# A change to a kernel

A Trainium2 kernel in Tile for eight cores. Each change is traced through the code before it is run; then its result is given, and at the end why.

## The inputs

From the reference program:

~~~python
kernel_name = 'mk_prb_d1_jaxref_r8_18aa20'
~~~

The reference program's inputs, by name, type and shape, before any split over the cores:

~~~text
L0_attn_x: bfloat16 [2, 1024, 256]
L0_attn_wq_down: bfloat16 [256, 192]
L0_attn_wq_nope: bfloat16 [192, 2048]
L0_attn_wq_rope: bfloat16 [192, 1024]
L0_attn_wkv_down: bfloat16 [256, 64]
L0_attn_wv_up: bfloat16 [64, 3072]
L0_attn_wk_nope: bfloat16 [64, 2048]
L0_attn_wk_rope: bfloat16 [64, 1024]
L0_attn_wo: bfloat16 [3072, 256]
L0_ffn_gate_w: bfloat16 [32, 256]
L0_ffn_w_gate_proj: bfloat16 [32, 96, 256]
L0_ffn_w_up_proj: bfloat16 [32, 96, 256]
L0_ffn_w_down_proj: bfloat16 [32, 256, 96]
~~~

## The kernel

This version passes the check below.

~~~python
import numpy as np
import ml_dtypes
import concourse.bass as bass
import concourse.tile as tile
from concourse import mybir
from concourse.kernels.custom_comms.mesh import tile_mesh_allgather_device, tile_mesh_alltoall_device
BF = mybir.dt.bfloat16
F32 = mybir.dt.float32
ACT = mybir.ActivationFunctionType
ALU = mybir.AluOpType
AX = mybir.AxisListType
ET = mybir.EngineType
G4 = ("core_b", "hbm")
CORES = [list(range(8))]
def input_shard_spec():
    return {
        "L0_attn_x": ("core_a", None, None),
        "L0_attn_wq_nope": (None, G4),
        "L0_attn_wq_rope": (None, G4),
        "L0_attn_wv_up": (None, G4),
        "L0_attn_wk_nope": (None, G4),
        "L0_attn_wk_rope": (None, G4),
        "L0_attn_wo": (G4, None),
        "L0_ffn_w_gate_proj": (G4, None, None),
        "L0_ffn_w_up_proj": (G4, None, None),
        "L0_ffn_w_down_proj": (G4, None, None),
    }
def _tables():
    inv = 1.0 / 10000.0 ** (np.arange(0, 64, 2, dtype=np.float32) / np.float32(64))
    fr = np.outer(np.arange(1024, dtype=np.float32), inv).astype(np.float32)
    c = np.cos(fr).T
    s = np.sin(fr).T
    cos = np.concatenate([c, c, c, c], 0)
    sin = np.concatenate([-s, s, -s, s], 0)
    return cos.astype(ml_dtypes.bfloat16), sin.astype(ml_dtypes.bfloat16)
def _consts():
    k = np.zeros((128, 288), np.float32)
    k[:, 0:128] = np.eye(128)
    k[:, 128:256] = 0.25 * np.eye(128)
    for r in range(8):
        for p in range(16):
            k[r * 16 + p, 256 + (r // 4) * 16 + p] = 1.0
    return k.astype(ml_dtypes.bfloat16)
def kernel(tc, ins, outs):
    nc = tc.nc
    out = outs[0]
    x = ins["L0_attn_x"]
    SCALE = 1.0 / 192.0**0.5
    RLO, RHI = 1e-30, 1e25
    cos_np, sin_np = _tables()
    cos_d = nc.inline_tensor(cos_np, name="ropecos")
    sin_d = nc.inline_tensor(sin_np, name="ropesin")
    k_d = nc.inline_tensor(_consts(), name="kconsts")
    with (
        tc.tile_pool(name="cst", bufs=1) as cp,
        tc.tile_pool(name="wrk", bufs=3) as wp,
        tc.tile_pool(name="pss", bufs=2, space=bass.MemoryType.PSUM) as psS,
        tc.tile_pool(name="psa", bufs=2, space=bass.MemoryType.PSUM) as psA,
        tc.tile_pool(name="psb", bufs=2, space=bass.MemoryType.PSUM) as psB,
        nc.allow_non_contiguous_dma(reason="weight layouts"),
    ):
        def big():
            return psS.tile([128, 1024], F32, name="s")
        def pa(dt=F32):
            return psA.tile([128, 512 if dt == F32 else 1024], dt, name="a")
        def pb(dt=F32):
            return psB.tile([128, 512 if dt == F32 else 1024], dt, name="b")
        xs = cp.tile([128, 8, 256], BF, name="xs")
        xv = x[0].rearrange("(j p) c -> p j c", p=128)
        nc.sync.dma_start(out=xs[:, 0:4, :], in_=xv[:, 0:4, :])
        nc.sync.dma_start(out=xs[:, 4:8, :], in_=xv[:, 4:8, :])
        kc = cp.tile([128, 288], BF, name="kc")
        nc.scalar.dma_start(out=kc[:], in_=k_d[:, :])
        ident = kc[:, 0:128]
        qident = kc[:, 128:256]
        sel = kc[:, 256:288]
        wqd = cp.tile([128, 2, 192], BF, name="wqd")
        nc.scalar.dma_start(out=wqd[:], in_=ins["L0_attn_wq_down"].rearrange("(h c) r -> c h r", c=128))
        wkn = cp.tile([64, 512], BF, name="wkn")
        nc.gpsimd.dma_start(out=wkn[:], in_=ins["L0_attn_wk_nope"][:, :])
        gw = cp.tile([32, 256], BF, name="gw")
        nc.gpsimd.dma_start(out=gw[:], in_=ins["L0_ffn_gate_w"][:, :])
        wqn = cp.tile([96, 2, 512], BF, name="wqn")
        nc.scalar.dma_start(out=wqn[:], in_=ins["L0_attn_wq_nope"].rearrange("(h r) n -> r h n", r=96))
        wg = cp.tile([128, 6, 256], BF, name="wg")
        wu = cp.tile([128, 6, 256], BF, name="wu")
        nc.sync.dma_start(out=wg[:], in_=ins["L0_ffn_w_gate_proj"].rearrange("e i c -> (e i) c").rearrange("(p k) c -> p k c", k=6))
        wqr = cp.tile([96, 2, 256], BF, name="wqr")
        nc.sync.dma_start(out=wqr[:], in_=ins["L0_attn_wq_rope"].rearrange("(h r) n -> r h n", r=96))
        wkvd = cp.tile([128, 2, 2, 64], BF, name="wkvd")
        nc.sync.dma_start(out=wkvd[:, :, 0, :], in_=ins["L0_attn_wkv_down"].rearrange("(h c) r -> c h r", c=128))
        wkr = cp.tile([64, 256], BF, name="wkr")
        nc.gpsimd.dma_start(out=wkr[:], in_=ins["L0_attn_wk_rope"][:, :])
        nc.sync.dma_start(out=wu[:], in_=ins["L0_ffn_w_up_proj"].rearrange("e i c -> (e i) c").rearrange("(p k) c -> p k c", k=6))
        cosT = cp.tile([128, 1024], BF, name="cosT")
        sinT = cp.tile([128, 1024], BF, name="sinT")
        nc.sync.dma_start(out=cosT[:], in_=cos_d[:, :])
        nc.sync.dma_start(out=sinT[:], in_=sin_d[:, :])
        wd = cp.tile([128, 2, 8, 96], BF, name="wd")
        for hh in range(2):
            nc.sync.dma_start(out=wd[:, hh, :, :], in_=ins["L0_ffn_w_down_proj"][:, hh * 128:(hh + 1) * 128, :].rearrange("e c i -> c e i"))
        wvu = cp.tile([64, 768], BF, name="wvu")
        nc.gpsimd.dma_start(out=wvu[:], in_=ins["L0_attn_wv_up"][:, :])
        wo = cp.tile([96, 8, 256], BF, name="wo")
        nc.sync.dma_start(out=wo[:], in_=ins["L0_attn_wo"].rearrange("(n d) c -> d n c", d=96))
        eps = cp.tile([128, 8], F32, name="eps")
        nc.gpsimd.memset(eps[:], 1e-5)
        mhalf = cp.tile([128, 8], F32, name="mhalf")
        nc.gpsimd.memset(mhalf[:], -0.5)
        va = cp.tile([128, 8, 65], BF, name="va")
        nc.gpsimd.memset(va[:, :, 64:65], 1.0)
        pid = nc.vector.partition_id()
        loc0 = nc.vector.snap((pid % 4) * 8)
        st = cp.tile([128, 8, 6], F32, name="st")
        mv = cp.tile([128, 8, 2], F32, name="mv")
        rstd = cp.tile([128, 8], F32, name="rstd")
        nbias = cp.tile([128, 8], F32, name="nbias")
        xn = cp.tile([128, 8, 256], BF, name="xn")
        xnT = cp.tile([128, 2, 1024], BF, name="xnT")
        wqdT = cp.tile([96, 2, 256], BF, name="wqdT")
        gwT = cp.tile([128, 2, 32], BF, name="gwT")
        wknT = cp.tile([128, 4, 64], BF, name="wknT")
        chT = cp.tile([128, 4, 256], BF, name="chT")
        bq = cp.tile([128, 2, 2, 2, 64], BF, name="bq")
        wqrP = cp.tile([128, 2, 256], BF, name="wqrP")
        wkrP = cp.tile([64, 4, 2, 32], BF, name="wkrP")
        wkrS = cp.tile([64, 2, 2, 32], BF, name="wkrS")
        wqrS = cp.tile([128, 2, 128], BF, name="wqrS")
        wgT = cp.tile([128, 6, 2, 2, 128], BF, name="wgT")
        wgTf = wgT[:].rearrange("p a b k e -> p (a b k) e")
        wdT = cp.tile([128, 6, 256], BF, name="wdT")
        wvT = cp.tile([96, 2, 4, 64], BF, name="wvT")
        wvo = cp.tile([128, 2, 256], BF, name="wvo")
        latT = cp.tile([128, 1024], BF, name="latT")
        KT = cp.tile([128, 4, 1024], BF, name="KT")
        QT = cp.tile([128, 4, 1024], BF, name="QT")
        hT = cp.tile([128, 6, 1024], BF, name="hT")
        wexp = cp.tile([128, 1024], BF, name="wexp")
        vcopy = lambda o, i: nc.vector.tensor_copy(out=o, in_=i)
        acopy = lambda o, i: nc.scalar.copy(o, i)
        with tc.manual_schedule(engines={ET.PE, ET.Activation, ET.Pool, ET.DVE}):
            def bn(j):
                nc.vector.bn_stats(out=st[:, j, :], in_=xs[:, j, :])
            def ag(j):
                nc.vector.bn_aggr(out=mv[:, j, :], in_=st[:, j, :])
            def rs_(hf):
                sl = slice(4 * hf, 4 * hf + 4)
                nc.gpsimd.tensor_tensor(out=rstd[:, sl], in0=mv[:, sl, 1], in1=eps[:, sl], op=ALU.add)
                nc.gpsimd.tensor_tensor(out=rstd[:, sl], in0=rstd[:, sl], in1=mhalf[:, sl], op=ALU.pow)
            def xtrans(hf, ev):
                pt = pa(BF)
                for ch in range(2):
                    for jj in range(4):
                        nc.tensor.transpose(pt[:, ch * 512 + jj * 128: ch * 512 + (jj + 1) * 128], xn[:, 4 * hf + jj, ch * 128:(ch + 1) * 128], ident)
                ev(xnT[:, :, hf * 512:(hf + 1) * 512], pt[:].rearrange("p (a b) -> p a b", a=2))
            blocks = [(w, ch, k) for k in range(6) for w in range(2) for ch in range(2)]
            def wtrans(n0, ev):
                pt = pb(BF)
                for n in range(8):
                    w, ch, k = blocks[n0 + n]
                    nc.tensor.transpose(pt[:, n * 128:(n + 1) * 128], (wg, wu)[w][:, k, ch * 128:(ch + 1) * 128], ident)
                ev(wgTf[:, n0:n0 + 8, :], pt[:].rearrange("p (a b) -> p a b", a=8))
            def wdtrans(k0, nk, ev):
                pt = pb(BF)
                for k in range(nk):
                    for hh in range(2):
                        nc.tensor.transpose(pt[:, k * 256 + hh * 128:k * 256 + (hh + 1) * 128], wd[:, hh, :, :].rearrange("p e (i k) -> p (e i) k", k=6)[:, :, k0 + k], ident)
                ev(wdT[:, k0:k0 + nk, :], pt[:, 0:nk * 256].rearrange("p (a b) -> p a b", a=nk))
            junk = cp.tile([128, 512], BF, name="junk")
            nc.vector.memset(junk[:], 0.0)
            pj = big()
            for i in range(9):
                nc.tensor.matmul(pj[:, 0:512], junk[:, 0:128], junk[:], start=True, stop=True)
            bn(0)
            bn(1)
            for j in range(2, 8):
                ag(j - 2)
                bn(j)
                if j == 5:
                    rs_(0)
            ag(6)
            ag(7)
            rs_(1)
            nc.gpsimd.tensor_copy(out=wkvd[:, :, 1, :], in_=wkvd[:, :, 0, :])
            for j in range(2):
                wv_ = wkr[:].rearrange("p (h f j) -> p h f j", h=4, j=2)[:, :, :, j]
                nc.gpsimd.tensor_copy(out=wkrP[:, :, j, :], in_=wv_)
                nc.gpsimd.tensor_copy(out=wkrS[:, :, 1 - j, :], in_=wv_[:, 0:2, :])
            ptw = pb(BF)
            for ch in range(2):
                for q in range(2):
                    nc.tensor.transpose(ptw[0:96, (q * 2 + ch) * 128:(q * 2 + ch + 1) * 128], wqd[:, ch, q * 96:(q + 1) * 96], ident)
            acopy(wqdT[:].rearrange("p a b -> p (a b)"), ptw[0:96, 0:512])
            ptn = pa(BF)
            for h in range(4):
                nc.tensor.transpose(ptn[:, h * 64: (h + 1) * 64], wkn[:, h * 128:(h + 1) * 128], ident[0:64, 0:64])
            for ch in range(2):
                nc.tensor.transpose(ptn[:, 256 + ch * 32: 256 + ch * 32 + 32], gw[:, ch * 128:(ch + 1) * 128], ident[0:32, 0:32])
            acopy(wknT[:].rearrange("p a b -> p (a b)"), ptn[:, 0:256])
            acopy(gwT[:].rearrange("p a b -> p (a b)"), ptn[:, 256:320])
            for hf in range(2):
                for j in range(4 * hf, 4 * hf + 4):
                    nc.vector.tensor_scalar(xn[:, j, :], xs[:, j, :], mv[:, j, 0:1], rstd[:, j:j + 1], ALU.subtract, ALU.mult)
            pc = big()
            for h in range(4):
                for q in range(2):
                    nc.tensor.matmul(pc[:, h * 256:(h + 1) * 256], wqn[:, q, h * 128:(h + 1) * 128], wqdT[:, q, :], start=q == 0, stop=q == 1)
            acopy(chT[:], pc[:].rearrange("p (a b) -> p a b", a=4))
            xtrans(0, acopy)
            xtrans(1, vcopy)
            pr = pb()
            for ch in range(2):
                for q in range(2):
                    nc.tensor.matmul(pr[:, ch * 256:(ch + 1) * 256], wqdT[:, q, ch * 128:(ch + 1) * 128], wqr[:, q, :], start=q == 0, stop=q == 1)
            for j in range(2):
                acopy(wqrP[:].rearrange("p a (h j f) -> p (a h) j f", h=4, j=2)[:, :, j, :],
                      pr[:].rearrange("p (ah f j) -> p ah f j", ah=8, j=2)[:, :, :, j])
                vcopy(wqrS[:].rearrange("p a (h j f) -> p a h j f", h=2, j=2)[:, :, :, 1 - j, :],
                      pr[:].rearrange("p (a h f j) -> p a h f j", a=2, h=4, j=2)[:, :, 0:2, :, j])
        with tc.manual_schedule(engines={ET.Pool}):
            pb_ = pa()
            for h in range(4):
                for ch in range(2):
                    o = ch * 256 + (h // 2) * 128 + (1 - h % 2) * 64
                    nc.tensor.matmul(pb_[:, o:o + 64], chT[:, h, ch * 128:(ch + 1) * 128], wknT[:, h, :], start=True, stop=True)
            def unit(u):
                J, k = 1 - u // 6, u % 6
                js = slice(J * 512, (J + 1) * 512)
                pg = pa()
                pu = pb()
                for ch in range(2):
                    nc.tensor.matmul(pg[:], wgT[:, k, 0, ch, :], xnT[:, ch, js], start=ch == 0, stop=ch == 1)
                for ch in range(2):
                    nc.tensor.matmul(pu[:], wgT[:, k, 1, ch, :], xnT[:, ch, js], start=ch == 0, stop=ch == 1)
                th = wp.tile([128, 512], F32, name="th", bufs=3)
                sg = wp.tile([128, 512], BF, name="sg", bufs=3)
                uw = wp.tile([128, 512], BF, name="uw", bufs=8)
                nc.scalar.activation(th[:], pg[:], ACT.Tanh, scale=0.5)
                nc.vector.scalar_tensor_tensor(out=sg[:], in0=th[:], scalar=1.0, in1=pg[:], op0=ALU.add, op1=ALU.mult)
                nc.vector.tensor_tensor(out=uw[:], in0=pu[:], in1=sg[:], op=ALU.mult)
                (nc.vector if u > 9 else nc.gpsimd).tensor_tensor(out=hT[:, k, js], in0=uw[:], in1=wexp[:, js], op=ALU.mult)
            pk = big()
            pl = pa()
            for J in range(2):
                for ch in range(2):
                    nc.tensor.matmul(pk[:, J * 512:(J + 1) * 512], wkvd[:, ch, :, :].rearrange("p a b -> p (a b)"), xnT[:, ch, J * 512:(J + 1) * 512], start=ch == 0, stop=ch == 1)
            for j in range(8):
                for ch in range(2):
                    nc.tensor.matmul(pl[:, j * 32:(j + 1) * 32], xnT[:, ch, j * 128:(j + 1) * 128], gwT[:, ch, :], start=ch == 0, stop=ch == 1)
            wtrans(0, acopy)
            lg = cp.tile([128, 8, 32], F32, name="lg")
            vcopy(lg[:].rearrange("p a b -> p (a b)"), pl[:, 0:256])
            acopy(latT[:], pk[:])
            acopy(bq[:].rearrange("p a b c d -> p (a b c d)"), pb_[:])
            ropes = {}
            def rope_start(which, pair, t2eng=None):
                pp = big()
                for J in range(2):
                    o = pp[:, J * 512:(J + 1) * 512]
                    if which == "k":
                        nc.tensor.matmul(o, wkrP[:, 2 * pair:2 * pair + 2, :, :].rearrange("p a b c -> p (a b c)"), latT[0:64, J * 512:(J + 1) * 512], start=True, stop=True)
                    else:
                        for ch in range(2):
                            nc.tensor.matmul(o, wqrP[:, ch, pair * 128:(pair + 1) * 128], xnT[:, ch, J * 512:(J + 1) * 512], start=ch == 0, stop=ch == 1)
                raw = wp.tile([128, 1024], BF, name="raw")
                acopy(raw[:], pp[:])
                sw = wp.tile([128, 1024], BF, name="sw")
                for a in range(4 if pair else 0):
                    b = a ^ 1
                    nc.sync.dma_start(out=sw[b * 32:(b + 1) * 32, :], in_=raw[a * 32:(a + 1) * 32, :])
                t2 = wp.tile([128, 1024], BF, name="t2")
                ropes[which, pair] = (raw, sw, t2)
            def rope_sw(which):
                pp = big()
                for J in range(2):
                    o = pp[:, J * 512:(J + 1) * 512]
                    if which == "k":
                        nc.tensor.matmul(o, wkrS[:].rearrange("p a b c -> p (a b c)"), latT[0:64, J * 512:(J + 1) * 512], start=True, stop=True)
                    else:
                        for ch in range(2):
                            nc.tensor.matmul(o, wqrS[:, ch, :], xnT[:, ch, J * 512:(J + 1) * 512], start=ch == 0, stop=ch == 1)
                raw, sw, t2 = ropes[which, 0]
                ropes[which, 0] = (raw, pp, t2)
            def rope_t2(which, pair, eng):
                raw, sw, t2 = ropes[which, pair]
                eng.tensor_tensor(out=t2[:], in0=sw[:], in1=sinT[:], op=ALU.mult)
            def rope_mul(which, pair):
                raw, sw, t2 = ropes[which, pair]
                t1 = wp.tile([128, 1024], BF, name="t1")
                nc.vector.tensor_tensor(out=t1[:], in0=raw[:], in1=cosT[:], op=ALU.mult)
                ropes[which, pair] = (t1, sw, t2)
            def rope_end(which, pair):
                dst = KT if which == "k" else QT
                t1, sw, t2 = ropes[which, pair]
                for q in range(2):
                    s = slice(q * 64, (q + 1) * 64)
                    nc.vector.tensor_tensor(out=dst[s, 2 * pair + q, :], in0=t1[s, :], in1=t2[s, :], op=ALU.add)
            def qabs(pair):
                pp = big()
                for J in range(2):
                    for ch in range(2):
                        nc.tensor.matmul(pp[:, J * 512:(J + 1) * 512], bq[:, ch, pair, :, :].rearrange("p a b -> p (a b)"), xnT[:, ch, J * 512:(J + 1) * 512], start=ch == 0, stop=ch == 1)
                acopy(QT[64:128, 2 * pair, :], pp[64:128, :])
                acopy(QT[0:64, 2 * pair + 1, :], pp[0:64, :])
            def latcopy(h, eng):
                lo = 64 if h % 2 == 0 else 0
                eng.tensor_copy(out=KT[lo:lo + 64, h, :], in_=latT[lo:lo + 64, :])
            top = cp.tile([128, 8, 8], F32, name="top")
            for j in range(8):
                nc.vector.max(out=top[:, j, :], in_=lg[:, j, :])
            lgl = cp.tile([128, 8, 8], F32, name="lgl")
            vcopy(lgl[:], lg[:, :, bass.ds(loc0, 8)])
            dt_ = cp.tile([128, 8, 16], F32, name="dt_")
            mx = top[:, :, 0:1].broadcast_to([128, 8, 8])
            nc.vector.tensor_tensor(out=dt_[:, :, 0:8], in0=top[:], in1=mx, op=ALU.subtract)
            nc.vector.tensor_tensor(out=dt_[:, :, 8:16], in0=lgl[:], in1=mx, op=ALU.subtract)
            ex = cp.tile([128, 8, 16], F32, name="ex")
            nc.scalar.activation(ex[:], dt_[:], ACT.Exp)
            rope_start("q", 0)
            rope_sw("q")
            msk = cp.tile([128, 8, 8], F32, name="msk")
            nc.vector.tensor_tensor(out=msk[:], in0=lgl[:], in1=top[:, :, 7:8].broadcast_to([128, 8, 8]), op=ALU.is_ge)
            latcopy(0, nc.vector)
            sm = cp.tile([128, 8], F32, name="sm")
            nc.vector.tensor_reduce(out=sm[:], in_=ex[:, :, 0:8], axis=AX.X, op=ALU.add)
            nc.vector.tensor_tensor(out=msk[:], in0=msk[:], in1=ex[:, :, 8:16], op=ALU.mult)
            nc.vector.reciprocal(out=sm[:], in_=sm[:])
            latcopy(1, nc.gpsimd)
            latcopy(2, nc.gpsimd)
            latcopy(3, nc.gpsimd)
            nc.vector.scalar_tensor_tensor(out=msk[:], in0=msk[:], scalar=0.5, in1=sm[:].unsqueeze(2).broadcast_to([128, 8, 8]), op0=ALU.mult, op1=ALU.mult)
            wrep = cp.tile([128, 64, 16], BF, name="wrep")
            vcopy(wrep[:], msk[:].rearrange("p a b -> p (a b)").unsqueeze(2).broadcast_to([128, 64, 16]))
            wtrans(8, acopy)
            rope_t2("q", 0, nc.vector)
            rope_mul("q", 0)
            rope_start("k", 0)
            pt = pa(BF)
            for j in range(8):
                nc.tensor.transpose(pt[:, j * 128:(j + 1) * 128], wrep[:, j * 8:(j + 1) * 8, :].rearrange("p a b -> p (a b)"), ident)
            acopy(wexp[:], pt[:])
            rope_sw("k")
            rope_t2("k", 0, nc.vector)
            wtrans(16, acopy)
            rope_mul("k", 0)
            qabs(0)
            rope_end("k", 0)
            pv = pa()
            for i in range(8):
                for ch in range(2):
                    nc.tensor.matmul(pv[:, i * 64:(i + 1) * 64], xnT[:, ch, i * 128:(i + 1) * 128], wkvd[:, ch, 0, :], start=ch == 0, stop=ch == 1)
            acopy(va[:, :, 0:64], pv[:].rearrange("p (a b) -> p a b", a=8))
            groups = {
                "B": [[(0, 0), (1, 256), (2, 512), (3, 768)]],
                "J": [[(0, 0), (1, 512)], [(2, 0), (3, 512)], [(4, 0), (5, 512), (7, 896)], [(6, 0)]],
            }
            T0 = {"A": 0, "B": 256, "J": 512}
            TN = {"A": 2, "B": 2, "J": 4}
            loc = {}
            pcs = {}
            ctxn = {}
            cT = {}
            po = {}
            part = {}
            rsall = cp.tile([128, 32], F32, name="rsall")
            rscol = {"J": 0, "B": 16, "A": 24}
            def mask(P, off):
                nc.gpsimd.affine_select(out=P[:, off:off + 128], in_=P[:, off:off + 128], pattern=[[1, 128]], compare_op=ALU.is_ge, fill=0.0, base=0, channel_multiplier=-1)
            def smm(ps, blk, h, i, off):
                t0 = max(T0[blk], 128 * i)
                w = T0[blk] + 128 * TN[blk] - t0
                nc.tensor.matmul(ps[:, off:off + w], KT[:, h, i * 128:(i + 1) * 128], QT[:, h, t0:t0 + w], start=True, stop=True)
                return t0, off + w
            def scores(blk, h, g):
                ps = big()
                P = wp.tile([128, 1024], BF, name="P", bufs=12)
                tot = 0
                for i, off in groups[blk][g]:
                    t0, e = smm(ps, blk, h, i, off)
                    loc[blk, h, i] = (P, off, t0)
                    tot = max(tot, e)
                nc.scalar.activation(P[:, 0:tot], ps[:, 0:tot], ACT.Exp, scale=SCALE)
                for i, off in groups[blk][g]:
                    if 128 * i >= T0[blk]:
                        mask(P, off)
            def scoresA(pair):
                ps = big()
                P = wp.tile([128, 1024], BF, name="P", bufs=12)
                for q in range(2):
                    for i, off in ((0, q * 512), (1, q * 512 + 256)):
                        t0, e = smm(ps, "A", 2 * pair + q, i, off)
                        loc["A", 2 * pair + q, i] = (P, off, t0)
                nc.scalar.activation(P[:].rearrange("p (q s) -> p q s", q=2)[:, :, 0:384], ps[:].rearrange("p (q s) -> p q s", q=2)[:, :, 0:384], ACT.Exp, scale=SCALE)
                for q in range(2):
                    mask(P, q * 512)
                    mask(P, q * 512 + 256)
            def pvmm(blk, h, jjs):
                if (blk, h) not in pcs:
                    pcs[blk, h] = pa()
                pc = pcs[blk, h]
                for jj in jjs:
                    j = T0[blk] // 128 + jj
                    for i in range(j + 1):
                        P, off, t0 = loc[blk, h, i]
                        o = off + 128 * j - t0
                        nc.tensor.matmul(pc[:, jj * 65:jj * 65 + 65], P[:, o:o + 128], va[:, i, :], start=i == 0, stop=i == j)
            def norm(blk, h):
                n = TN[blk]
                if blk not in ctxn:
                    ctxn[blk] = cp.tile([128, n, 256], BF, name="ctxn" + blk)
                    cT[blk] = cp.tile([128, 2, n * 128], BF, name="cT" + blk)
                pcv = pcs[blk, h][:, 0:n * 65].rearrange("p (a b) -> p a b", a=n)
                c0 = rscol[blk] + h * n
                rs = rsall[:, c0:c0 + n]
                nc.vector.reciprocal(out=rs, in_=pcv[:, :, 64])
                nc.vector.tensor_tensor(out=ctxn[blk][:, :, h * 64:(h + 1) * 64], in0=pcv[:, :, 0:64], in1=rs.unsqueeze(2).broadcast_to([128, n, 64]), op=ALU.mult)
            def ctxT(blk, pair):
                n = TN[blk]
                pt = pa(BF)
                for jj in range(n):
                    nc.tensor.transpose(pt[:, jj * 128:(jj + 1) * 128], ctxn[blk][:, jj, pair * 128:(pair + 1) * 128], ident)
                vcopy(cT[blk][:, pair, :], pt[:, 0:n * 128])
            def tailA():
                pc = big()
                pcv = pc[:].rearrange("p (h j b) -> p h j b", h=4, j=2)
                rs = rsall[:, 24:32].rearrange("p (h j) -> p h j", h=4)
                ctxn["A"] = cp.tile([128, 2, 256], BF, name="ctxnA")
                cT["A"] = cp.tile([128, 2, 256], BF, name="cTA")
                cv = ctxn["A"][:].rearrange("p j (h c) -> p h j c", h=4)
                for hp in range(2):
                    for h in (2 * hp, 2 * hp + 1):
                        for j in range(2):
                            for i in range(j + 1):
                                P, off, t0 = loc["A", h, i]
                                o = off + 128 * j - t0
                                nc.tensor.matmul(pcv[:, h, j, 0:65], P[:, o:o + 128], va[:, i, :], start=i == 0, stop=i == j)
                    sl = slice(2 * hp, 2 * hp + 2)
                    nc.vector.reciprocal(out=rs[:, sl, :], in_=pcv[:, sl, :, 64])
                    nc.vector.tensor_tensor(out=cv[:, sl, :, :], in0=pcv[:, sl, :, 0:64], in1=rs[:, sl, :].unsqueeze(3).broadcast_to([128, 2, 2, 64]), op=ALU.mult)
                okr = cp.tile([128, 32], F32, name="okr")
                okn = cp.tile([128, 1], F32, name="okn")
                part["A"] = cp.tile([128, 516], BF, name="partA")
                nc.vector.tensor_scalar(okr[:], rsall[:], RLO, None, ALU.is_ge)
                nc.vector.scalar_tensor_tensor(out=okr[:], in0=rsall[:], scalar=RHI, in1=okr[:], op0=ALU.is_le, op1=ALU.mult)
                nc.vector.tensor_reduce(out=okn[:], in_=okr[:], axis=AX.X, op=ALU.add)
                nc.vector.tensor_scalar(part["A"][:, 512:516], okn[:].broadcast_to([128, 4]), -1.0, 32.0, ALU.mult, ALU.add)
                pt = pa(BF)
                for hp in range(2):
                    for jj in range(2):
                        nc.tensor.transpose(pt[:, hp * 256 + jj * 128:hp * 256 + (jj + 1) * 128], ctxn["A"][:, jj, hp * 128:(hp + 1) * 128], ident)
                    vcopy(cT["A"][:, hp, :], pt[:, hp * 256:(hp + 1) * 256])
            def down(blk, jp):
                po[blk, jp] = pb()
                t0 = T0[blk] // 128 + 2 * jp
                nc.tensor.matmul(po[blk, jp][:], qident, xs[:, t0:t0 + 2, :].rearrange("p a b -> p (a b)"), start=True, stop=False)
                for q in range(2):
                    for k in range(6):
                        nc.tensor.matmul(po[blk, jp][:, q * 256:(q + 1) * 256], hT[:, k, (t0 + q) * 128:(t0 + q + 1) * 128], wdT[:, k, :], start=False, stop=False)
            def proj(blk, pair):
                for jj in range(TN[blk]):
                    nc.tensor.matmul(po[blk, jj // 2][:, (jj % 2) * 256:(jj % 2 + 1) * 256], cT[blk][:, pair, jj * 128:(jj + 1) * 128], wvo[:, pair, :], start=False, stop=pair == 1 and jj % 2 == 1)
            def evac(blk):
                n = TN[blk]
                if blk not in part:
                    part[blk] = cp.tile([128, n * 256], BF, name="part" + blk)
                if n == 4:
                    acopy(part[blk][:, 0:512], po[blk, 0][:])
                    vcopy(part[blk][:, 512:1024], po[blk, 1][:])
                else:
                    acopy(part[blk][:, 0:256], po[blk, 0][:, 0:256])
                    vcopy(part[blk][:, 256:512], po[blk, 0][:, 256:512])
            got = {}
            red = {}
            every = {}
            XW = {"J": 1024, "B": 512, "A": 516}
            def send(blk):
                if blk not in got:
                    got[blk] = cp.tile([128, XW[blk]], BF, name="got" + blk)
                tile_mesh_alltoall_device(tc, got[blk][:], part[blk][:], "R (S p) f -> S (R p) f", replica_groups=CORES, stream=blk)
            def reduce(blk):
                n = TN[blk]
                xw = XW[blk]
                if blk not in red:
                    red[blk] = cp.tile([32, xw], BF, name="red" + blk)
                    every[blk] = cp.tile([128, 2, xw], BF, name="every" + blk)
                hw = n * 128
                for q in range(2):
                    e = xw if q else hw
                    ps = pa()
                    nc.tensor.matmul(ps[0:32, 0:e - q * hw], sel, got[blk][:, q * hw:e], start=True, stop=True)
                    (vcopy if q else acopy)(red[blk][:, q * hw:e], ps[0:32, 0:e - q * hw])
                tile_mesh_allgather_device(tc, every[blk][:], red[blk][:], "R (b p) f -> S (R p) b f", {"b": 2}, replica_groups=CORES, stream=blk)
                for b in range(2):
                    (nc.scalar if b and blk == "A" else nc.sync).dma_start(out=out[b, T0[blk]:T0[blk] + 128 * n, :].rearrange("(j p) c -> p j c", p=128), in_=every[blk][:, b, 0:n * 256].rearrange("p (j c) -> p j c", j=n))
            def exact_attention():
                Qf = QT[:].rearrange("p h t -> p (h t)")
                Kf = KT[:].rearrange("p h t -> p (h t)")
                with tc.For_i(0, 4, 1) as h:
                    for j in range(8):
                        blk = "A" if j < 2 else "B" if j < 4 else "J"
                        jj = j - T0[blk] // 128
                        w = 128 * (j + 1)
                        ps = big()
                        for s0 in range(0, w, 512):
                            e = min(w, s0 + 512)
                            nc.tensor.matmul(ps[:, s0:e], Qf[:, bass.ds(h * 1024 + j * 128, 128)], Kf[:, bass.ds(h * 1024 + s0, e - s0)], start=True, stop=True)
                        sc = wp.tile([128, 1024], F32, name="sc", bufs=2)
                        vcopy(sc[:, 0:w], ps[:, 0:w])
                        nc.gpsimd.affine_select(out=sc[:, j * 128:w], in_=sc[:, j * 128:w], pattern=[[-1, 128]], compare_op=ALU.is_ge, fill=-3.4e38, base=0, channel_multiplier=1)
                        mx_ = wp.tile([128, 1], F32, name="mx_")
                        nc.vector.tensor_reduce(out=mx_[:], in_=sc[:, 0:w], axis=AX.X, op=ALU.max)
                        nc.vector.tensor_scalar(sc[:, 0:w], sc[:, 0:w], mx_[:], None, ALU.subtract)
                        P = wp.tile([128, 1024], BF, name="P", bufs=12)
                        nc.scalar.activation(P[:, 0:w], sc[:, 0:w], ACT.Exp, scale=SCALE)
                        pt = pa(BF)
                        for i in range(j + 1):
                            nc.tensor.transpose(pt[:, i * 128:(i + 1) * 128], P[:, i * 128:(i + 1) * 128], ident)
                        PT = wp.tile([128, 1024], BF, name="P", bufs=12)
                        vcopy(PT[:, 0:w], pt[:, 0:w])
                        pc = pa()
                        for i in range(j + 1):
                            nc.tensor.matmul(pc[:, 0:65], PT[:, i * 128:(i + 1) * 128], va[:, i, :], start=i == 0, stop=i == j)
                        ri = wp.tile([128, 1], F32, name="ri")
                        nc.vector.reciprocal(out=ri[:], in_=pc[:, 64:65])
                        nc.vector.tensor_scalar(ctxn[blk][:, jj, bass.ds(h * 64, 64)], pc[:, 0:64], ri[:], None, ALU.mult)
                for blk in ("J", "B", "A"):
                    ctxT(blk, 0)
                    ctxT(blk, 1)
                    for jp in range(TN[blk] // 2):
                        down(blk, jp)
                    proj(blk, 0)
                    proj(blk, 1)
                    evac(blk)
                    send(blk)
                    reduce(blk)
            def wvprep1():
                pt = pb(BF)
                for h in range(4):
                    for q in range(2):
                        nc.tensor.transpose(pt[0:96, (q * 4 + h) * 64:(q * 4 + h + 1) * 64], wvu[:, h * 192 + q * 96:h * 192 + (q + 1) * 96], ident[0:64, 0:64])
                vcopy(wvT[:].rearrange("p q h l -> p (q h l)"), pt[0:96, 0:512])
            def wvprep2():
                pw = pa()
                for h in range(4):
                    for q in range(2):
                        nc.tensor.matmul(pw[(h % 2) * 64:(h % 2) * 64 + 64, (h // 2) * 256:(h // 2 + 1) * 256], wvT[:, q, h, :], wo[:, 2 * h + q, :], start=q == 0, stop=q == 1)
                acopy(wvo[:].rearrange("p a b -> p (a b)"), pw[:])
            rope_end("q", 0)
            wvprep1()
            wdtrans(0, 4, acopy)
            fill = {
                (0, 1): [lambda: rope_start("q", 1), lambda: rope_t2("q", 1, nc.gpsimd)],
                (0, 2): [lambda: rope_mul("q", 1)],
                (0, 3): [lambda: rope_start("k", 1), lambda: rope_t2("k", 1, nc.gpsimd)],
                (1, 0): [lambda: rope_mul("k", 1), lambda: wdtrans(4, 2, acopy)],
                (1, 1): [lambda: qabs(1)],
                (1, 2): [lambda: rope_end("q", 1)],
                (1, 3): [lambda: rope_end("k", 1)],
                (2, 1): [wvprep2],
            }
            fu = {(0, 0): 0, (0, 1): 1, (0, 2): 2, (0, 3): 3, (1, 0): 4, (1, 2): 5, (1, 3): 6, (2, 0): 7, (2, 2): 8, (2, 3): 9, (3, 0): 10, (3, 2): 11}
            for h in range(4):
                for g in range(4):
                    scores("J", h, g)
                    if h > 0 and g == 1:
                        pvmm("J", h - 1, [0, 1])
                    if h > 0 and g == 2:
                        pvmm("J", h - 1, [2, 3])
                        norm("J", h - 1)
                    for f in fill.get((h, g), []):
                        f()
                    if (h, g) in fu:
                        unit(fu[h, g])
                if h == 2:
                    ctxT("J", 0)
            scores("B", 0, 0)
            pvmm("J", 3, [0, 1])
            scores("B", 1, 0)
            pvmm("J", 3, [2, 3])
            norm("J", 3)
            down("J", 0)
            scores("B", 2, 0)
            down("J", 1)
            ctxT("J", 1)
            proj("J", 0)
            scores("B", 3, 0)
            proj("J", 1)
            evac("J")
            send("J")
            for h in range(4):
                if h % 2 == 0:
                    scoresA(h // 2)
                pvmm("B", h, [0, 1])
                norm("B", h)
            ctxT("B", 0)
            ctxT("B", 1)
            reduce("J")
            tailA()
            down("B", 0)
            proj("B", 0)
            proj("B", 1)
            evac("B")
            send("B")
            down("A", 0)
            proj("A", 0)
            proj("A", 1)
            evac("A")
            send("A")
            reduce("B")
            reduce("A")
        ones = cp.tile([128, 1], BF, name="ones")
        nc.gpsimd.memset(ones[:], 1.0)
        pf = pb()
        nc.tensor.matmul(pf[0:1, 0:2], ones[:], every["A"][:, :, 512], start=True, stop=True)
        bad = cp.tile([1, 1], mybir.dt.int32, name="bad")
        badf = cp.tile([1, 1], F32, name="badf")
        nc.vector.tensor_reduce(out=badf[:], in_=pf[0:1, 0:2], axis=AX.X, op=ALU.add)
        vcopy(bad[:], badf[:])
        nbad = nc.values_load(bad[:], skip_runtime_bounds_check_because="only compared with zero, never used as an address")
        with tc.If(nbad > 0):
            exact_attention()
~~~

## The check

Each version is built for the chip and then run in the instruction-level simulator with its race detector on. The run must end, and the outputs must be finite and agree with the reference within bounds. A version can fail by a data race, a semaphore race, a deadlock, NaN or inf, wrong values, a read of memory that it has not written, or a refusal by the build. The simulator fills memory that was never written with NaN and refuses most reads of bytes that still belong to an earlier tile. Tile gives a tile its slot at its first write; tiles of one tag take their slots in the order in which the code first writes them, while other ready work may be reordered; a deadlock over slots is found when the kernel is built. The race detector takes semaphore waits and drains, with what follows from them, as order. Queue order serves between TensorE's matmuls and transposes, except in the row-tile case below; on another engine it does not order a compute instruction's write after an earlier compute instruction's read, whatever the distance. It also counts as data races, when nothing orders them, two engines on one PSUM bank and 32-partition quadrant, reads included; two matmuls from different row tiles of one tiling mode into one bank and quadrant; and two Pool instructions in which different Q7 cores both read or both write the same 16 partitions, the cores being counted from each operand's start partition. A wait on an engine's compute instruction covers its earlier compute instructions. Most reads of SBUF or PSUM bytes last written under another tensor's name are refused, padding included.

## Change 1, to the kernel above

~~~diff
--- before.py
+++ after.py
@@ -456,9 +456,11 @@
                 for q in range(2):
                     for k in range(6):
                         nc.tensor.matmul(po[blk, jp][:, q * 256:(q + 1) * 256], hT[:, k, (t0 + q) * 128:(t0 + q + 1) * 128], wdT[:, k, :], start=False, stop=False)
-            def proj(blk, pair):
-                for jj in range(TN[blk]):
-                    nc.tensor.matmul(po[blk, jj // 2][:, (jj % 2) * 256:(jj % 2 + 1) * 256], cT[blk][:, pair, jj * 128:(jj + 1) * 128], wvo[:, pair, :], start=False, stop=pair == 1 and jj % 2 == 1)
+            def proj(blk, jp):
+                for pair in range(2):
+                    for q in range(2):
+                        jj = 2 * jp + q
+                        nc.tensor.matmul(po[blk, jp][:, q * 256:(q + 1) * 256], cT[blk][:, pair, jj * 128:(jj + 1) * 128], wvo[:, pair, :], start=False, stop=pair == 1 and q == 1)
             def evac(blk):
                 n = TN[blk]
                 if blk not in part:
@@ -528,8 +530,7 @@
                     ctxT(blk, 1)
                     for jp in range(TN[blk] // 2):
                         down(blk, jp)
-                    proj(blk, 0)
-                    proj(blk, 1)
+                        proj(blk, jp)
                     evac(blk)
                     send(blk)
                     reduce(blk)
@@ -573,37 +574,35 @@
                         unit(fu[h, g])
                 if h == 2:
                     ctxT("J", 0)
-            scores("B", 0, 0)
+            scoresA(0)
             pvmm("J", 3, [0, 1])
-            scores("B", 1, 0)
+            scoresA(1)
             pvmm("J", 3, [2, 3])
             norm("J", 3)
+            scores("B", 0, 0)
+            scores("B", 1, 0)
+            tailA()
+            scores("B", 2, 0)
+            ctxT("J", 1)
+            scores("B", 3, 0)
+            for h in range(4):
+                pvmm("B", h, [0, 1])
+                norm("B", h)
             down("J", 0)
-            scores("B", 2, 0)
+            proj("J", 0)
             down("J", 1)
-            ctxT("J", 1)
-            proj("J", 0)
-            scores("B", 3, 0)
             proj("J", 1)
             evac("J")
             send("J")
-            for h in range(4):
-                if h % 2 == 0:
-                    scoresA(h // 2)
-                pvmm("B", h, [0, 1])
-                norm("B", h)
             ctxT("B", 0)
             ctxT("B", 1)
-            reduce("J")
-            tailA()
             down("B", 0)
             proj("B", 0)
-            proj("B", 1)
             evac("B")
             send("B")
+            reduce("J")
             down("A", 0)
             proj("A", 0)
-            proj("A", 1)
             evac("A")
             send("A")
             reduce("B")
~~~

### Trace

1. The diff, hunk by hunk.
   - `proj` now takes `(blk, jp)`: it loops pair then q into `po[blk, jp]` and reads `cT[blk][:, pair, jj*128..]`.
   - `exact_attention` calls `proj(blk, jp)` inside its jp loop.
   - In the main sequence, `scoresA(0)` and `scoresA(1)` move up around `pvmm("J", 3, ...)`. `tailA()` moves to between `scores("B", 1, 0)` and `scores("B", 2, 0)`. The four `pvmm`/`norm` calls of B follow all B scores. `down`/`proj` of J come after them, and `reduce("J")` now follows `send("B")`.
   - Tags touched: `s`, `a`, `b` in PSUM (two slots each) and `P` (12 slots). Among the `cst` tiles, `rsall`, `okr`, `okn`, `partA`, `ctxnA` and `cTA` are touched.

2. The new `proj`. For J, jp=0: pair 0 gives jj=0,1 into columns 0:256 and 256:512 of `po["J",0]`, and pair 1 does the same. The last matmul, q=1, has stop set. For jp=1, jj=2,3 reads `cT` columns 256:512, inside its 512 width. For B and A, TN=2, so jp=0 covers jj=0,1. Each output region still gets both pairs once. All pass `start=False`, after `down`'s `qident` matmul with `start=True` over all 512 columns. The has_written bits for the bank are therefore set by that first matmul, and nothing later in the group clears them. The sums keep the same terms.

3. Does each `proj` find both halves of `cT`? For J, `ctxT("J", 0)` ran after h=2 and `ctxT("J", 1)` stands before `down("J", 0)`. For B, `ctxT("B", 0)` and `ctxT("B", 1)` precede `down("B", 0)`. For A, `tailA` writes `cT["A"][:, hp, :]` for hp=0 and 1. In `exact_attention` both `ctxT` calls precede the jp loop. Every read has its writer.

4. PSUM slots of tag `b`. The order is `po["J",0]`, `po["J",1]`, then `po["B",0]`, `po["A",0]`. The two J tiles fill both slots and `evac("J")` reads them before `down("B", 0)`. The B tile then takes the first freed slot and A the next. There is no cycle.

5. Tag `a`. `pcs["J",3]` is read by `norm("J", 3)`. Then come the `pt` of `tailA`, the `pt` of `ctxT("J", 1)`, and `pcs["B",0]` to `pcs["B",3]`, each read by its `norm` before the next-but-one is written. After that come the two transposes of `ctxT("B", ...)`. No tile waits for a later one.

6. Tag `P`, 12 slots. The J scores take indices 0 to 15. Then `scoresA(0)`=16, `scoresA(1)`=17, B heads 0 to 3 =18 to 21. Index 16 takes the slot of index 4 (J h=1 g=0) and 17 that of 5, whose readers, `pvmm("J", 1, ...)`, ran during h=2. Index 21 takes that of 9 (J h=2 g=1), read by `pvmm("J", 2, ...)` during h=3. The J h=3 tiles, 12 to 15, are never displaced. The slot question closes on these counts.

7. Tag `s` in `tailA`. `pc = big()` is read by the reciprocal and multiply for both hp before a second later `big()` needs its slot. `scores("B", 2, 0)` takes the other slot after B head 1's exp. `scores("B", 3, 0)` needs the slot of `pc`, whose readers are already written down. This closes.

8. Does `tailA` read only what precedes it? Its `loc["A", h, i]` entries come from `scoresA(0)` (heads 0, 1) and `scoresA(1)` (heads 2, 3), both earlier. The next reader is `nc.vector.tensor_scalar(okr[:], rsall[:], RLO, None, ALU.is_ge)`, which takes all 32 columns of `rsall`.

9. Who writes those 32 columns? `rscol = {"J": 0, "B": 16, "A": 24}`. `norm("J", h)` writes h*4 to h*4+3: columns 0:4, 4:8, 8:12 and 12:16, the last by `norm("J", 3)`, ahead of `tailA`. `tailA` itself writes 24:32 through `rs`. Columns 16:24 are written only by `norm("B", h)`, at 16+2h for two columns: 16:18 for h=0, 22:24 for h=3. Before the change, that loop preceded `tailA()`. Now it follows it.

10. Could an earlier write or a reordering fill columns 16:24? `rsall = cp.tile([128, 32], F32, name="rsall")` has no memset, and no other printed line writes it. Tile's dependencies go by code order: the `okr` read is before the `norm("B", h)` writes, so these become writes that wait for the read. On every schedule the read meets 8 columns, 32 bytes per partition, never written. The second instruction, `scalar_tensor_tensor(out=okr[:], in0=rsall[:], ...)`, repeats the read.

11. What would follow from the value, NaN by the simulator's fill? If both comparisons gave 0, `okr` would sum to 24, and `part["A"][:, 512:516]` would be 32-24=8 in place of 0. `nbad` would then be positive and `exact_attention()` would run needlessly. That later path does not undo the earlier read of unwritten bytes.

12. The remaining moves, briefly. `part["A"]` is created in `tailA`, before `evac("A")`. `got["J"]` is filled by `send("J")` before `reduce("J")`. All collectives keep one code order on all cores: send J, send B, reduce J, send A, reduce B, reduce A. Each block has its own stream name and buffers. The helper's internals are left out.

13. Weighing. The slot orders, the accumulation groups and the new `proj` close. The read of `rsall` columns 16:24 in `tailA` is certain and met well before any output. The forecast is a failure as a read of never-written memory. The nearest alternative is that the same read is reported as NaN on the way.

Verdict before the run: it reads memory that it has not written, or goes out of bounds (chance of passing: 4 in 100).

### Result

The version read memory that it had not written, or went out of bounds.

~~~text
concourse.bass_interp.WorkerFailure: Worker process crashed during simulation: 1 (exit code 1), 2 (exit code 1), 3 (exit code 1), 4 (exit code 1), 5 (exit code 1), 6 (exit code 1), 7 (exit code 1), 8 (exit code 1)
Worker 1 raised RuntimeError: Attempt to read data for sbuf tensor rsall_440 (id: 63) accessed memory that's partially uninitialized
(The other workers' errors are in this exception's `raised`, and on stderr.)
~~~

## Trying a fix

Steps 9 and 10 found it: the partially uninitialized `rsall_440` is `rsall`, whose columns 16:24 lack their B values at the `okr` read. The moved `tailA()` set it off; only its count must wait for `norm("B", 3)`, so the count alone moves.

~~~diff
--- before.py
+++ after.py
@@ -438,4 +438,10 @@
                     nc.vector.reciprocal(out=rs[:, sl, :], in_=pcv[:, sl, :, 64])
                     nc.vector.tensor_tensor(out=cv[:, sl, :, :], in0=pcv[:, sl, :, 0:64], in1=rs[:, sl, :].unsqueeze(3).broadcast_to([128, 2, 2, 64]), op=ALU.mult)
+                pt = pa(BF)
+                for hp in range(2):
+                    for jj in range(2):
+                        nc.tensor.transpose(pt[:, hp * 256 + jj * 128:hp * 256 + (jj + 1) * 128], ctxn["A"][:, jj, hp * 128:(hp + 1) * 128], ident)
+                    vcopy(cT["A"][:, hp, :], pt[:, hp * 256:(hp + 1) * 256])
+            def count_ok():
                 okr = cp.tile([128, 32], F32, name="okr")
                 okn = cp.tile([128, 1], F32, name="okn")
@@ -445,9 +451,4 @@
                 nc.vector.tensor_reduce(out=okn[:], in_=okr[:], axis=AX.X, op=ALU.add)
                 nc.vector.tensor_scalar(part["A"][:, 512:516], okn[:].broadcast_to([128, 4]), -1.0, 32.0, ALU.mult, ALU.add)
-                pt = pa(BF)
-                for hp in range(2):
-                    for jj in range(2):
-                        nc.tensor.transpose(pt[:, hp * 256 + jj * 128:hp * 256 + (jj + 1) * 128], ctxn["A"][:, jj, hp * 128:(hp + 1) * 128], ident)
-                    vcopy(cT["A"][:, hp, :], pt[:, hp * 256:(hp + 1) * 256])
             def down(blk, jp):
                 po[blk, jp] = pb()
@@ -589,4 +590,5 @@
                 pvmm("B", h, [0, 1])
                 norm("B", h)
+            count_ok()
             down("J", 0)
             proj("J", 0)
~~~

`count_ok()` now follows all writers: J fills 0:16, `tailA` 24:32 and the B norms 16:24, so all 32 columns are written. `part["A"]` still exists before `evac("A")`, at width 516, and no tile is added. The risk left is a fault hidden behind the first one, in the collectives' new order; step 12 speaks against it. Chance of passing: 88 in 100.

The patched version passed the check.

The pass confirms that the full read of `rsall` was the only fault the check met, with the new `proj` and the other moves kept; the patched version was not run on a chip. The patch cures the fault. It gives up only the early count: those four Vector instructions now stand behind the B norms, while the rest of `tailA` stays early. The printed code shows no other full read of `rsall`.

## Why change 1 failed

The rule comes from the check and the code: a Vector instruction's read must meet only bytes already written, and a tile without a memset is ready for such a whole read only after the last of its partial writers. Before the change, code order alone protected the count: all four B norms stood ahead of `tailA()`.

On a chip (not run) the guard would judge leftover bytes in place of B's reciprocals: a bad B sum could go unnoticed, or `exact_attention` could start needlessly. The code settles that the guard is broken; ordinary inputs could still give right outputs.

The trace in hindsight. The forecast was right, and by the true cause. Steps 9 and 10 decided it and hold: the first divides the columns among the `rscol` offsets, the second adds that no memset precedes the read. One sentence of step 6 is too strong: tiles 12 to 15 are not "never displaced", since `exact_attention` writes 16 more `P` tiles, and by the same count tiles 24 to 27 take their slots. Their readers, the `pvmm("J", 3, ...)` calls, come before that in the code, so the step's conclusion stands.

The result settles the alternative in step 13: the simulator refused the read before any NaN was reported. The pass of the patched version agrees with the closed doubts about slots, the new `proj` and the collective order, which it keeps. Step 12 left the helper's internals aside, and nothing turned on them.

To carry over. When a block is moved earlier, list every column of each shared tile that it reads whole, and find the writer of each column in the new order; a check that reads all of a tile must follow the last partial writer.
